# A change to a kernel

A Trainium2 kernel in Tile for eight cores. Each change is traced through the code before it is run; then its result is given, and at the end why.

## The inputs

From the reference program:

~~~python
kernel_name = 'mk_recurrent_d1_jaxref_r4_7fabcd'
_drawn_inputs = setup_float32
def setup_float32(seed: int=0):
    np.random.seed(seed)
    _w = jnp.asarray
    def _L0_attn_setup():
        import jax, jax.numpy as jnp
        import numpy as np
        B, S, D = (4, 512, 256)
        SCALE = 1.0 / np.sqrt(D)
        key = jax.random.key(0)
        k1, k2, k3 = jax.random.split(key, 3)
        x = jax.random.normal(k1, (B, S, D), dtype=jnp.float32)
        bound = 1.0 / np.sqrt(D)
        W_qk = jax.random.uniform(k2, (D, D), minval=-bound, maxval=bound, dtype=jnp.float32)
        W_v = jax.random.uniform(k3, (D, D), minval=-bound, maxval=bound, dtype=jnp.float32)
        alibi_slope = jnp.full((1,), 0.5, dtype=jnp.float32)
        return {'x': x, 'W_qk': W_qk, 'W_v': W_v, 'alibi_slope': alibi_slope}
    _L0_attn_in = _L0_attn_setup()
    def _L0_ffn_setup():
        import math
        import jax, jax.numpy as jnp
        import numpy as np
        B, S, D, F, E = (8, 512, 256, 1024, 8)
        CAPACITY_FACTOR = 1.0
        key = jax.random.key(0)
        k1, k2, k3, k4 = jax.random.split(key, 4)
        x = jax.random.normal(k1, (B, S, D), dtype=jnp.float32)
        Wr = jax.random.normal(k2, (D, E), dtype=jnp.float32) * (1.0 / math.sqrt(D))
        W1 = jax.random.normal(k3, (E, D, F), dtype=jnp.float32) * (1.0 / math.sqrt(D))
        W2 = jax.random.normal(k4, (E, F, D), dtype=jnp.float32) * (1.0 / math.sqrt(F))
        return {'x': x, 'Wr': Wr, 'W1': W1, 'W2': W2}
    _L0_ffn_in = _L0_ffn_setup()
    _d = {'L0_attn_x': _L0_attn_in['x'], 'L0_attn_W_qk': _L0_attn_in['W_qk'], 'L0_attn_W_v': _L0_attn_in['W_v'], 'L0_attn_alibi_slope': _L0_attn_in['alibi_slope'], 'L0_ffn_Wr': _L0_ffn_in['Wr'], 'L0_ffn_W1': _L0_ffn_in['W1'], 'L0_ffn_W2': _L0_ffn_in['W2']}
    _x0 = _d['L0_attn_x']
    _d['L0_attn_x'] = jax.random.normal(jax.random.fold_in(jax.random.key(0), 1), (2, 2048, 256), dtype=_x0.dtype)
    del _x0
    return _d
def setup_float32(seed=0):
    import zlib
    import numpy as np
    out = dict(_drawn_inputs(seed))
    spreads = {}
    factors = {'L0_attn_W_qk': 3.262}
    for name, (base, spread) in spreads.items():
        noise = np.random.default_rng([zlib.crc32(name.encode()), seed]).standard_normal(out[name].shape)
        drawn = base * np.exp(spread * noise) if base else spread * noise
        out[name] = jnp.asarray(drawn.astype(out[name].dtype))
    for name, factor in factors.items():
        out[name] = (out[name] * factor).astype(out[name].dtype)
    return out
def setup_inputs():
    return {k: jnp.asarray(v).astype(jnp.bfloat16) for k, v in setup_float32(0).items()}
~~~

## The kernel

This version passes the check below. Parts that the changes do not touch are left out, as marked.

~~~python
import numpy as np
import concourse.bass as bass
from concourse import mybir
from concourse.libnrt import PhysicalAddress
from concourse.replica_groups import logical_to_physical_core_id, get_dma_mask_from_physical
BF = mybir.dt.bfloat16
F32 = mybir.dt.float32
I32 = mybir.dt.int32
ALU = mybir.AluOpType
ACT = mybir.ActivationFunctionType
AX = mybir.AxisListType
ENG = mybir.EngineType
D = 256
F = 1024
E = 8
CAP = 512
EPS = 1e-5
PHASES = (0, 1, 2, 3)
BANKS = {"b": 3, "t": 2, "m": 2}
DIRECT = (2, 3)
def input_shard_spec():
    ax = ("core_a", "core_b", "hbm")
    return {"L0_ffn_W1": (ax, None, None), "L0_ffn_W2": (ax, None, None)}
def _percore():
    t = np.zeros((8, 8), np.float32)
    for c in range(8):
        t[c, 0] = c - 8
        t[c, 1] = -128 * (c % 4)
        t[c, 2] = c // 4
        t[c, 3:7] = [16 * (c // 4) + 4 * j + c % 4 for j in range(4)]
    return t
class _Plan:
    def __init__(self):
        self.ops, self.writer, self.readers = [], {}, {}
    def __call__(self, engs, fn, r="", w="", dur=0.0, pre=0.0, lat=0.0, ps=None, bias=0.0):
        if isinstance(engs, str):
            engs = {engs: dur}
        r, w = r.split(), w.split()
        i = len(self.ops)
        deps = sorted({p for k in r for p in self.writer[k]})
        self.ops.append(dict(i=i, engs=engs, fn=fn, deps=deps, pre=pre, lat=lat, ps=ps, bias=bias, r=r, w=w))
        for k in r:
            self.readers.setdefault(k, []).append(i)
        for k in w:
            self.writer.setdefault(k, []).append(i)
            if k in ("rxq", "stq"):
                self.writer[k] = [i]
        return i
    def order(self, free, bufs, look=0.08, xlat=0.17, slat=None):
        ops = self.ops
        slat = slat or {}
        n = len(ops)
        succ = [[] for _ in ops]
        for o in ops:
            for d in o["deps"]:
                succ[d].append(o["i"])
        prio = [0.0] * n
        for i in range(n - 1, -1, -1):
            o = ops[i]
            m = min(o["engs"].values())
            prio[i] = m + o["lat"] + o["bias"] + max([prio[s] + ops[s]["pre"] + 0.12 for s in succ[i]] + [0.0])
        end, eng, start = {}, {}, {}
        free = dict(free)
        slots = {t: [0.0] * b for t, b in bufs.items()}
        held = {t: [] for t in bufs}
        todo = set(range(n))
        out = []
        while todo:
            cands = []
            for i in todo:
                o = ops[i]
                if any(d not in end for d in o["deps"]):
                    continue
                slot = 0.0
                if o["ps"]:
                    tag, name = o["ps"]
                    q = held[tag]
                    if len(q) >= bufs[tag]:
                        rs = self.readers.get(q[-bufs[tag]], [])
                        if any(x not in end for x in rs):
                            continue
                        slot = max([end[x] for x in rs]) + xlat
                best = None
                for e, d in o["engs"].items():
                    t = max(free.get(e, 0.0), slot)
                    for p in o["deps"]:
                        t = max(t, end[p] + ops[p]["lat"] + o["pre"] + (xlat if eng[p] != e else slat.get(e, 0.1)))
                    if best is None or t + d < best[0] + best[2]:
                        best = (t, e, d)
                cands.append((best[0], -prio[i], i, best))
            if not cands:
                raise RuntimeError("no operation can start")
            t0 = min(c[0] for c in cands)
            _, _, i, (t, e, d) = min((c for c in cands if c[0] <= t0 + look), key=lambda c: (c[1], c[0]))
            start[i], end[i], eng[i] = t, t + d, e
            free[e] = t + d
            if ops[i]["ps"]:
                held[ops[i]["ps"][0]].append(ops[i]["ps"][1])
            todo.discard(i)
            out.append(i)
        out.sort(key=lambda i: (start[i], i))
        return [(ops[i], eng[i], start[i], end[i]) for i in out]
def kernel(tc, ins, outs):
    nc = tc.nc
    x, out = ins["L0_attn_x"], outs[0]
    xf = x[:, :, :].rearrange("b s d -> (b s) d")
    of = out[:, :, :].rearrange("b s d -> (b s) d")
    pid = nc.sync.partition_id()
    pcore = nc.inline_tensor(_percore(), name="pcore_tab")
    with (
        tc.sbuf_pool(name="sb", bufs=1) as sb,
        tc.tile_pool(name="dr", bufs=1, space=bass.MemoryType.DRAM) as dr,
# ... lines 113 to 116 left out
    ):
        V, S, G, T = nc.vector, nc.scalar, nc.gpsimd, nc.tensor
        eng_of = {"v": V, "s": S, "g": G, "t": T}
        tiles = {}
        def new(name, shape, dtype=F32):
            tiles[name] = sb.tile(shape, dtype, name=name)
            return tiles[name]
        def bank(tag, name, shape, dtype=F32):
            tiles[name] = {"b": pb, "t": pt, "m": pm}[tag].tile(shape, dtype, name=name, tag=tag)
            return tiles[name]
        st_own, em_own = new("st_own", [128, 8]), new("em_own", [128, 4])
        st_all, em_all = new("st_all", [128, 8, 8]), new("em_all", [128, 8, 4])
        fin = [new(f"fin{j}", [128, 8, D], BF) for j in range(4)]
        gbuf = dr.tile([4, 8, 128, D], BF, name="gbuf")
        def iota(t, pattern, mul):
            G.iota(t[:], pattern=pattern, base=0, channel_multiplier=mul, allow_small_or_imprecise_dtypes=True)
        pmi = new("pmi", [128, 128])
        iota(pmi, [[1, 128]], -1)
        iota8 = new("iota8", [128, 8])
# ... lines 136 to 140 left out
        ) as cc:
            sem_e, sem_g, sem_f, sem_s = cc.sems[0], cc.sems[1:5], cc.sems[5:10], cc.sems[10]
            with tc.manual_schedule(engines={ENG.PE, ENG.Activation, ENG.DVE, ENG.Pool}):
# ... lines 144 to 152 left out
                for h in range(2):
                    nc.sync.dma_start(out=xo[h][:], in_=xv[bass.ds(bsel, 1), bass.ds(ksel, 1), :, 2 * h:2 * h + 2].rearrange("b k p j d -> (b k p) j d"))
                pc = new("pc", [128, 8])
                nc.sync.dma_start(out=pc[:], in_=pcore[bass.ds(pid, 1), :].broadcast_to([128, 8]))
                xb = [new(f"xb{c}", [128, 4, D], BF) for c in range(4)]
                xbs = xf[bass.ds(bsel * 2048, 2048), :].rearrange("(c t p) d -> c p t d", t=4, p=128)
                wqk = new("wqk", [128, 2, D], BF)
                w1 = [new(f"w1_{h}", [128, 2, 512], BF) for h in range(2)]
                w1s = ins["L0_ffn_W1"][0, :, :].rearrange("(a p) (h f) -> h p a f", p=128, h=2)
                for h in range(2):
                    nc.sync.dma_start(out=w1[h][:], in_=w1s[h])
                nc.sync.dma_start(out=wqk[:], in_=ins["L0_attn_W_qk"][:, :].rearrange("(a p) e -> p a e", p=128))
                nc.sync.dma_start(out=xb[0][:], in_=xbs[0])
                w2 = new("w2", [128, 8, D], BF)
                wv = new("wv", [128, 2, D], BF)
                warm = new("warm", [128, 512], BF)
                V.memset(warm[:], 0.0)
                wact = new("wact", [128, 2])
                V.memset(wact[:], 1.0)
                S.activation(out=wact[:, 0:1], in_=wact[:, 0:1], func=ACT.Sqrt)
                wp = pw.tile([128, 512], F32, name="wp")
                def keep_clock(n):
                    for _ in range(n):
                        T.matmul(wp[:], lhsT=warm[:, 0:128], rhs=warm[:], start=True, stop=True)
# ... lines 177 to 211 left out
                def centered(dst_ps, w, blk):
                    for a in range(2):
                        T.matmul(dst_ps, lhsT=(cent if a == blk else negj)[:], rhs=w[:, a, :], start=(a == 0), stop=(a == 1))
# ... lines 215 to 225 left out
                sloff = new("sloff", [128, 4])
                V.tensor_scalar(out=sloff[:], in0=offs[:], scalar1=slope[:], scalar2=None, op0=ALU.mult)
                op = _Plan()
                def released(key, at):
                    op("x" + key, None, w=key, dur=0.0, pre=0.0, lat=at)
                for k, at in (("xo0", 3.65), ("xo1", 4.05), ("pc", 4.25), ("w1_0", 5.05), ("w1_1", 5.85), ("wqk", 6.25), ("xb0", 7.05)):
                    released(k, at)
                def affine(e, out_, in_, scale, bias_):
                    if e == "s":
                        S.activation(out=out_, in_=in_, func=ACT.Identity, scale=scale, bias=bias_)
                    else:
                        eng_of[e].tensor_scalar(out=out_, in0=in_, scalar1=scale, scalar2=bias_, op0=ALU.mult, op1=ALU.add)
                def copy(e, out_, in_):
                    if e == "s":
                        S.copy(out_, in_)
                    else:
                        eng_of[e].tensor_copy(out_, in_)
                def evac(src, dst, r, w, shape_view, engs):
                    op(engs, lambda e: copy(e, shape_view(dst), tiles[src][:]), r=r, w=w)
                def transposes(name, src, n, r):
                    def fn(e):
                        ps = bank("t", name, [128, n, 128], BF)
                        for t in range(n):
                            T.transpose(ps[:, t, :], src(t), ident[:])
                    op("t", fn, r=r, w=name, dur=(0.107 if name.startswith("xops") else 0.066) * n, ps=("t", name))
                EV = {"v": 0.33, "s": 0.48}
                xoT = [new(f"xoT{h}", [128, 2, 2, 128], BF) for h in range(2)]
                mvo = new("mvo", [128, 4, 2])
                def stats(t):
                    st = new(f"st{t}", [128, 6])
                    def a(e):
                        V.bn_stats(out=st[:], in_=xown[t])
                    def b(e):
                        V.bn_aggr(out=mvo[:, t, :], in_=st[:])
                    op("v", a, r=f"xo{t // 2}", w=f"st{t}", dur=0.34)
                    op("v", b, r=f"st{t}", w="mvo", dur=0.07)
                for h in range(2):
                    transposes(f"xops{h}", lambda i, h=h: xo[h][:, i % 2, (i // 2) * 128:(i // 2 + 1) * 128], 4, f"xo{h}")
                    op({"s": 0.48}, lambda e, h=h: copy(e, xoT[h][:].rearrange("p a t q -> p (a t) q"), tiles[f"xops{h}"][:]), r=f"xops{h}", w=f"xoT{h}")
                for t in range(4):
                    stats(t)
                def logits(e):
                    lg = bank("m", "lg", [128, 4, E])
                    for j in range(4):
                        for i in range(4):
                            T.matmul(lg[:, j, :], lhsT=xoT[j // 2][:, i // 2, j % 2, :], rhs=(wrh, wrl)[i % 2][:, i // 2, :], start=(i == 0), stop=(i == 3))
                op("t", logits, r="xoT0 xoT1", w="lg", dur=0.52, ps=("m", "lg"))
                rso, nbo = st_own[:, 0:4], st_own[:, 4:8]
                std = new("std", [128, 4])
                op("s", lambda e: S.activation(out=std[:], in_=mvo[:, :, 1], func=ACT.Sqrt, bias=epsb[:]), r="mvo", w="std", dur=0.19)
                op("s", lambda e: S.activation(out=wact[:, 1:2], in_=wact[:, 1:2], func=ACT.Exp), r="std", w="exptab", dur=1.37)
                op("v", lambda e: V.reciprocal(out=rso, in_=std[:]), r="std", w="rso", dur=0.09)
                op("v", lambda e: V.scalar_tensor_tensor(out=nbo, in0=mvo[:, :, 0], scalar=-1.0, in1=rso, op0=ALU.mult, op1=ALU.mult), r="rso mvo", w="nbo", dur=0.07)
                lmx = new("lmx", [128, 4])
                cand = new("cand", [128, 4, E])
                op("v", lambda e: V.tensor_reduce(out=lmx[:], in_=tiles["lg"][:], axis=AX.X, op=ALU.max), r="lg", w="lmx", dur=0.1)
                for j in range(4):
                    op("v", lambda e, j=j: V.scalar_tensor_tensor(out=cand[:, j, :], in0=tiles["lg"][:, j, :], scalar=lmx[:, j:j + 1], in1=iota8[:], op0=ALU.is_equal, op1=ALU.mult), r="lg lmx", w="cand", dur=0.07)
                state = {}
                def argmax(e):
                    state["em"] = V.tensor_reduce(out=em_own[:], in_=cand[:], axis=AX.X, op=ALU.min)
                op("v", argmax, r="cand", w="em", dur=0.1)
                def share(e, all_, own, sem):
                    inc = cc.remote_dma_broadcast_einops(all_[:], own[:], remote_sem=sem, repeat="R p f -> S p R f")
                    cc.wait_inc(sem, inc, acquire=[all_[:]])
                def share_experts(e):
                    share(e, em_all, em_own, sem_e)
                    def after(dma):
                        tc.add_manual_dep(dma.ins, state["em"].ins.name, mybir.DependencyInfo(mybir.DependencyClass.Sync, mybir.DependencyReason.DATA), reason="load behind the exchange")
                    for c in range(1, 4):
                        after(nc.sync.dma_start(out=xb[c][:], in_=xbs[c]))
                    after(nc.sync.dma_start(out=w2[:], in_=ins["L0_ffn_W2"][0, :, :].rearrange("(a p) d -> p a d", p=128)))
                    after(nc.sync.dma_start(out=wv[:], in_=ins["L0_attn_W_v"][:, :].rearrange("(a p) e -> p a e", p=128)))
                op("g", lambda e: share(e, st_all, st_own, sem_s), r="nbo rso", w="sents", dur=0.05)
                op("d", None, r="sents", w="exs", pre=0.25, dur=0.14, lat=0.25)
                op("g", share_experts, r="em sents", w="sent", dur=0.05)
                op("d", None, r="sent", w="ex", pre=0.25, dur=0.14, lat=0.25)
                prev = "ex"
                for k, t in (("xb1", 0.8), ("xb2", 0.8), ("xb3", 0.8), ("w2", 1.6), ("wv", 0.4)):
                    op("d", None, r="sent " + prev, w=k, pre=0.8 if prev == "ex" else -0.7, dur=t, lat=0.75)
                    prev = k
                bias = [new(f"bias{o}", [128, 512]) for o in range(4)]
                for o in range(4):
                    op({"s": 0.71, "v": 0.46, "g": 0.75}, lambda e, o=o: affine(e, bias[o][:], rel[:], slope[:], sloff[:, o:o + 1]), r="em" if o else "", w=f"bias{o}" if o else "braw")
                npc = new("npc", [128, 1])
                pen = new("pen", [128, 512])
# ... lines 312 to 319 left out
                def first_slot(e):
                    T.matmul(bank("b", "bps", [32, 1])[:], lhsT=sc[:, 0:32], rhs=ones[:], start=True, stop=True)
                def column_table(e):
                    ct = bank("b", "ct", [32, 129])
                    T.matmul(ct[:, 128:129], lhsT=m33[:, 0:32], rhs=ones[:], start=True, stop=True)
                    T.matmul(ct[:, 0:128], lhsT=dm[:], rhs=tri[:], start=True, stop=True)
                op("t", first_slot, r="sc", w="bps", dur=0.04, ps=("b", "bps"))
                op("t", column_table, r="m dm", w="ct", dur=0.12, ps=("b", "ct"))
                bnd = new("bnd", [32, 1])
                op("v", lambda e: V.tensor_copy(bnd[:], tiles["bps"][:]), r="bps", w="bnd", dur=0.07)
                op("s", lambda e: S.copy(tab[:, 0:129], tiles["ct"][:]), r="ct", w="tab", dur=0.16)
                ge = [new(f"ge{h}", [32, w_], BF) for h, w_ in ((0, 128), (1, 384))]
                for h, sl, d in ((0, slice(0, 128), 0.14), (1, slice(128, 512), 0.31)):
                    op("v", lambda e, h=h, sl=sl: V.tensor_scalar(out=ge[h][:], in0=iotas[:, sl], scalar1=bnd[:, 0:1], scalar2=None, op0=ALU.is_ge), r="bnd", w=f"ge{h}", dur=d)
                dv = {}
                def slots_0(e):
                    dps = bank("b", "dps0", [128, 1, 130])
                    T.matmul(dps[:, 0, :], lhsT=ge[0][:], rhs=tab[:], start=True, stop=True)
                def slots_1(e):
                    dps = bank("b", "dps1", [128, 3, 130])
                    for t in range(3):
                        T.matmul(dps[:, t, :], lhsT=ge[1][:, t * 128:(t + 1) * 128], rhs=tab[:], start=True, stop=True)
# ... lines 342 to 361 left out
                NO = {"v": 0.26, "s": 0.49, "g": 0.53}
# ... lines 363 to 370 left out
                def query(a):
                    def fn(e):
                        ps = bank("b", f"qps{a}", [128, 512])
                        for kk in range(2):
                            T.matmul(ps[:], lhsT=wqk[:, kk, a * 128:(a + 1) * 128], rhs=xnoT[kk][:].rearrange("p t q -> p (t q)"), start=(kk == 0), stop=(kk == 1))
                    return fn
                for a in range(2):
                    op("t", query(a), r="xnoT0 xnoT1 wqk", w=f"qps{a}", dur=0.5, ps=("b", f"qps{a}"))
                    op({"s": 0.48, "v": 0.6}, lambda e, a=a: S.mul(qT[a][:], tiles[f"qps{a}"][:], 1.0 / 16.0) if e == "s" else V.tensor_scalar(out=qT[a][:], in0=tiles[f"qps{a}"][:], scalar1=1.0 / 16.0, scalar2=None, op0=ALU.mult), r=f"qps{a}", w=f"qT{a}")
                lsh = [new(f"lsh{i}", [128, 4, E]) for i in range(3)]
                hp = new("hp", [128, 4])
                hsum, hinv = new("hsum", [128, 4]), new("hinv", [128, 4])
                op("v", lambda e: V.tensor_tensor(out=lsh[0][:], in0=tiles["lg"][:], in1=lmx[:].unsqueeze(2).broadcast_to([128, 4, E]), op=ALU.subtract), r="lg lmx", w="lsh0", dur=0.1)
                op("v", lambda e: V.tensor_tensor(out=lsh[1][:], in0=lsh[0][:], in1=rso.unsqueeze(2).broadcast_to([128, 4, E]), op=ALU.mult), r="lsh0 rso", w="lsh1", dur=0.1)
                op("s", lambda e: S.activation(out=lsh[2][:], in_=lsh[1][:], func=ACT.Exp), r="lsh1 exptab", w="lsh2", dur=0.12)
                op("v", lambda e: V.tensor_reduce(out=hsum[:], in_=lsh[2][:], axis=AX.X, op=ALU.add), r="lsh2", w="hsum", dur=0.1)
                op("v", lambda e: V.reciprocal(out=hinv[:], in_=hsum[:]), r="hsum", w="hinv", dur=0.09)
                op("v", lambda e: V.scalar_tensor_tensor(out=hp[:], in0=hinv[:], scalar=0.5, in1=rso, op0=ALU.mult, op1=ALU.mult), r="hinv rso", w="hp", dur=0.07)
                s2 = st_all[:].rearrange("p (b k) s -> p b k s", b=2)
                sdf, sst = new("sdf", [128, 4, 8]), new("sst", [128, 4, 8])
# ... lines 391 to 401 left out
                wvT = new("wvT", [128, 2, D], BF)
                transposes("wvps", lambda i: wv[:, i % 2, (i // 2) * 128:(i // 2 + 1) * 128], 4, "wv")
                op(EV, lambda e: copy(e, wvT[:].rearrange("p a (b q) -> p (a b) q", b=2), tiles["wvps"][:]), r="wvps", w="wvT")
                emf, oh, oho = new("emf", [128, 32]), new("oh", [128, E, 32], BF), new("oho", [128, 4, E], BF)
                op({"v": 0.09}, lambda e: V.tensor_copy(emf[:].rearrange("p (b j k) -> p b j k", b=2, j=4), em_v), r="ex", w="emf")
                op({"v": 0.34}, lambda e: V.tensor_tensor(out=oh[:], in0=emf[:].unsqueeze(1).broadcast_to([128, E, 32]), in1=iota8[:].unsqueeze(2).broadcast_to([128, E, 32]), op=ALU.is_equal), r="emf", w="oh")
                op({"v": 0.1}, lambda e: V.tensor_tensor(out=oho[:], in0=em_own[:].unsqueeze(2).broadcast_to([128, 4, E]), in1=iota8[:].unsqueeze(1).broadcast_to([128, 4, E]), op=ALU.is_equal), r="em", w="oho")
                before, e128 = new("before", [32, 4]), new("e128", [128, 4])
                op({"v": 0.07}, lambda e: V.tensor_scalar(out=before[:], in0=pc[0:32, 3:7], scalar1=iota32[:], scalar2=None, op0=ALU.is_gt), r="pc em", w="before")
                op({"v": 0.07}, lambda e: V.tensor_scalar(out=e128[:], in0=em_own[:], scalar1=128.0, scalar2=1024.0, op0=ALU.mult, op1=ALU.add), r="em", w="e128")
                def column_counts(e):
                    cps = bank("m", "cps", [32, E])
                    for q in range(E):
                        T.matmul(cps[:, q:q + 1], lhsT=oh[:, q, :], rhs=ones[:], start=True, stop=True)
# ... lines 416 to 418 left out
                def ranks(e):
                    rk = bank("m", "rk", [128, 4, E])
                    flat = rk[:].rearrange("p j e -> p (j e)")
                    T.matmul(flat, lhsT=strict[:], rhs=oho[:].rearrange("p j e -> p (j e)"), start=True, stop=False)
                    T.matmul(flat, lhsT=ones32[0:32, :], rhs=ccol[:].rearrange("p j e -> p (j e)"), start=False, stop=True)
# ... lines 424 to 438 left out
                def up(t, h):
                    def fn(e):
                        ps = bank("b", f"hps{t}{h}", [128, 4, 128])
                        for fb in range(4):
                            for a in range(2):
                                T.matmul(ps[:, fb, :], lhsT=w1c[h][:, a, fb * 128:(fb + 1) * 128], rhs=xeT[t][:, a, :], start=(a == 0), stop=(a == 1))
                    return fn
                def relu(t, h):
                    def fn(e):
                        if e == "s":
                            S.activation(out=hT[t][h][:], in_=tiles[f"hps{t}{h}"][:], func=ACT.Relu)
                        else:
                            V.tensor_scalar(out=hT[t][h][:], in0=tiles[f"hps{t}{h}"][:], scalar1=0.0, scalar2=None, op0=ALU.max)
                    return fn
                def down(t):
                    def fn(e):
                        ps = bank("m", f"yps{t}", [128, D])
                        for fb in range(8):
                            T.matmul(ps[:], lhsT=hT[t][fb // 4][:, fb % 4, :], rhs=w2[:, fb, :], start=(fb == 0), stop=(fb == 7))
                    return fn
                def send(t):
                    def fn(e):
                        inc = cc.remote_dma_broadcast_einops(gbuf[t], gs[t][:], remote_sem=sem_g[t], repeat="R p f -> S R p f")
                        state[f"sent{t}"] = inc
                    return fn
# ... lines 464 to 473 left out
                def attend_out(j):
                    def project(e):
                        oT = state[f"oT{j}"]
                        ps = bank("m", f"spo{j}", [128, D])
                        for a in range(2):
                            T.matmul(ps[:], lhsT=oT[:, a, :], rhs=wvT[:, a, :], start=(a == 0), stop=(a == 1))
                    op("t", project, r=f"oT{j} wvT" + (f" gg{j}" if j in DIRECT else ""), w=f"spo{j}", dur=0.27, ps=("m", f"spo{j}"))
                sn = [new(f"sn{j}", [128, D], BF) for j in range(4)]
                for j in range(4):
# ... lines 483 to 488 left out
                    def score(c, j=j):
                        def fn(e):
                            ps = bank("b", f"sps{j}{c}", [128, 512])
                            for a in range(2):
                                T.matmul(ps[:], lhsT=qT[a][:, j * 128:(j + 1) * 128], rhs=xnT[c][a][:].rearrange("p t q -> p (t q)"), start=(a == 0), stop=(a == 1))
                        return fn
                    for c in range(nch):
                        op("t", score(c), r=f"qT0 qT1 xnT{c}", w=f"sps{j}{c}", dur=0.52, ps=("b", f"sps{j}{c}"))
                        op("v", lambda e, c=c, j=j, sbf=sbf, mx=mx: V.tensor_tensor_reduce(out=sbf[:, c, :], in0=tiles[f"sps{j}{c}"][:], in1=bias[j - c][:], scale=1.0, scalar=-3.0e38, op0=ALU.add, op1=ALU.max, accum_out=mx[:, c:c + 1]), r=f"sps{j}{c} bias{j - c}", w=f"sbf{j}", dur=0.61)
                    op("v", lambda e, mx=mx, nmx=nmx: V.tensor_reduce(out=nmx[:], in_=mx[:], axis=AX.X, op=ALU.max, negate=True), r=f"sbf{j}", w=f"nmx{j}", dur=0.07)
                    op("s", lambda e, p=p, sbf=sbf, nmx=nmx, l=l: S.activation(out=p[:].rearrange("p a b -> p (a b)"), in_=sbf[:].rearrange("p a b -> p (a b)"), func=ACT.Exp, bias=nmx[:], accum_out=l[:]), r=f"sbf{j} nmx{j} exptab", w=f"p{j}", dur=0.29 + 0.425 * nch)
                    op("v", lambda e, rl=rl, l=l: V.reciprocal(out=rl[:], in_=l[:]), r=f"p{j}", w=f"rl{j}", dur=0.07)
                    op("v", lambda e, rl=rl, rlh=rlh, j=j: V.tensor_tensor(out=rlh[:], in0=rl[:], in1=hp[:, j:j + 1], op=ALU.mult), r=f"rl{j} hp", w=f"rlh{j}", dur=0.07)
                    for c in range(nch):
                        nm = f"pps{j}{c}"
                        transposes(nm, lambda b, p=p, c=c: p[:, 4 * c + b, :], 4, f"p{j}")
                        op(EV, lambda e, pT=pT, c=c, nm=nm: copy(e, pT[:, 4 * c:4 * c + 4, :], tiles[nm][:]), r=nm, w=f"pT{j}")
                    def values(a, j=j, nch=nch, pT=pT):
                        def fn(e):
                            ps = bank("m", f"ops{j}", [128, 2, 128]) if a == 0 else tiles[f"ops{j}"]
                            for kb in range(4 * nch):
                                T.matmul(ps[:, a, :], lhsT=xn[kb // 4][:, kb % 4, a * 128:(a + 1) * 128], rhs=pT[:, kb, :], start=(kb == 0), stop=(kb == 4 * nch - 1))
                        return fn
# ... lines 512 to 515 left out
                    state[f"oT{j}"] = oT
                    state[f"rlh{j}"] = rlh
                    if j not in DIRECT:
                        attend_out(j)
                        op({"s": 0.36, "v": 0.39}, lambda e, j=j, rlh=rlh: S.activation(out=sn[j][:], in_=tiles[f"spo{j}"][:], func=ACT.Copy, scale=rlh[:]) if e == "s" else V.tensor_scalar(out=sn[j][:], in0=tiles[f"spo{j}"][:], scalar1=rlh[:], scalar2=None, op0=ALU.mult), r=f"spo{j} rlh{j}", w=f"sn{j}")
                op.writer["rxq"] = op.writer["stq"] = []
                gflat = gbuf[:].rearrange("t r p d -> (t r p) d")
                def gather(j):
                    def fn(e):
                        if j == PHASES[0]:
                            for t in range(4):
                                cc.wait_inc(sem_g[t], state[f"sent{t}"], acquire=[gbuf[t]])
                        G.indirect_dma_start(out=gt[j][:], out_offset=None, in_=gflat, in_offset=bass.IndirectOffsetOnAxis(ap=cidx[:, j:j + 1], axis=0), oob_is_err=False)
                    return fn
                for i, j in enumerate(PHASES):
                    op("g", gather(j), r="gr0 gr1 gr2 gr3 cidx" + (f" gtq{PHASES[i - 1]}" if i else ""), w=f"gtq{j}", dur=0.96)
                    op("d", None, r=f"gtq{j}", w=f"gt{j}", pre=0.5, dur=0.19, lat=0.75)
                    thn, pr, pr2 = (new(f"{nm}{j}", [128, D], BF) for nm in ("thn", "pr", "prs"))
                    op("s", lambda e, j=j, thn=thn: S.activation(out=thn[:], in_=gt[j][:], func=ACT.Tanh, scale=hp[:, j:j + 1]), r=f"gt{j} hp exptab", w=f"thn{j}", dur=0.4)
                    if j in DIRECT:
                        op("v", lambda e, j=j, thn=thn, pr=pr: V.scalar_tensor_tensor(out=pr[:], in0=thn[:], scalar=1.0, in1=gt[j][:], op0=ALU.add, op1=ALU.mult), r=f"thn{j} gt{j}", w=f"gg{j}", dur=0.34)
                        attend_out(j)
                        op("v", lambda e, j=j, pr=pr, pr2=pr2: V.scalar_tensor_tensor(out=pr2[:], in0=tiles[f"spo{j}"][:], scalar=state[f"rlh{j}"][:], in1=pr[:], op0=ALU.mult, op1=ALU.mult), r=f"spo{j} rlh{j} gg{j}", w=f"prs{j}", dur=0.4)
                    else:
                        op("v", lambda e, j=j, pr=pr: V.tensor_tensor(out=pr[:], in0=sn[j][:], in1=gt[j][:], op=ALU.mult), r=f"sn{j} gt{j}", w=f"pr{j}", dur=0.2)
# ... lines 541 to 543 left out
                    for q in range(2):
                        op("rx", None, r=f"snd{j} rxq", w=f"rxq rx{j}{q}", dur=0.6)
                        op(f"u{j}{q}", None, r=f"rx{j}{q}", w=f"iss{j}{q}", dur=0.7)
                        op("store", None, r=f"iss{j}{q} stq", w=f"stq st{j}{q}", dur=0.63)
                        op(f"e{j}{q}", None, r=f"st{j}{q}", w=f"end{j}{q}", dur=1.3)
                plan = op.order({"t": 4.0, "v": 3.6, "s": 3.6, "g": 3.1, "d": 6.0}, BANKS, slat={"t": 0.0})
                last = 4.0
                for o, e, t0, t1 in plan:
                    if e == "t":
                        gap = t0 - last
                        if t0 < 13.0 and gap > 0.45:
                            keep_clock(int((gap - 0.1) / 0.3))
                        last = t1
                    if o["fn"]:
                        o["fn"](e)
            ov = of.rearrange("(b j k p) d -> j b p k d", b=2, j=4, k=4)
            def pieces(j):
                if j != PHASES[-1]:
                    return [(sem_f[j], slice(0, 128))]
                return [(sem_f[j], slice(0, 64)), (sem_f[4], slice(64, 128))]
            for arm in tc.SwitchCoreId([ENG.Pool, ENG.SP]):
# ... lines 565 to 584 left out
~~~

## The check

Each version is built for the chip and then run in the instruction-level simulator with its race detector on. The run must end, and the outputs must be finite and agree with the reference within bounds. A version can fail by a data race, a semaphore race, a deadlock, NaN or inf, wrong values, a read of memory that it has not written, or a refusal by the build. The simulator fills memory that was never written with NaN and refuses most reads of bytes that still belong to an earlier tile. Tile gives a tile its slot at its first write; tiles of one tag take their slots in the order in which the code first writes them, while other ready work may be reordered; a deadlock over slots is found when the kernel is built. The race detector takes semaphore waits and drains, with what follows from them, as order. Queue order serves between TensorE's matmuls and transposes, except in the row-tile case below; on another engine it does not order a compute instruction's write after an earlier compute instruction's read, whatever the distance. It also counts as data races, when nothing orders them, two engines on one PSUM bank and 32-partition quadrant, reads included; two matmuls from different row tiles of one tiling mode into one bank and quadrant; and two Pool instructions in which different Q7 cores both read or both write the same 16 partitions, the cores being counted from each operand's start partition. A wait on an engine's compute instruction covers its earlier compute instructions. Most reads of SBUF or PSUM bytes last written under another tensor's name are refused, padding included.

## Change 1, to the kernel above

~~~diff
--- before.py
+++ after.py
@@ -15,8 +15,8 @@
 E = 8
 CAP = 512
 EPS = 1e-5
-PHASES = (0, 1, 2, 3)
-BANKS = {"b": 3, "t": 2, "m": 2}
+PHASES = (0, 1, 3, 2)
+BANKS = {'b': 3, 't': 2, 'm': 2}
 DIRECT = (2, 3)
 def input_shard_spec():
     ax = ("core_a", "core_b", "hbm")
@@ -29,6 +29,17 @@
         t[c, 2] = c // 4
         t[c, 3:7] = [16 * (c // 4) + 4 * j + c % 4 for j in range(4)]
     return t
+ORDER = """
+39g 11v 7t 13v 43g 9t 15v 8s 17v 10v 12v 14v 16v k2 19t 18v 20s 21s 23v 27v 24v 25v k1 77t 26v 22v 28v 83v 29g 86s 31g 75t 85g 84v 140v 78s 139v 44v
+81t 40g 76s 101v 46v 79t 102v 82s 137g 47v 48v 87t 105v 103g 80s 49t 138v 89t 50t 104g 51v 88v 90s 142t 52v 111g 53v 113s 54v 91t 143v 112g 106s 114v
+55t 141v 56t 92v 41g 42s 115t 117t 57v 58v 59v 93t 116s 127g 63v 60v 118s 64v 67v 109t 61g 71v 94s 68v 107t 72v 110v 128s 244t 108v 129g 130s 45v 193t
+65g 119s 95v 131t 245v 120s 133t 242t 69g 132v 134s 194v 208t 122s 121g 243v 153t 248t 154s 73g 195v 209v 163t 155t 164s 96v 196s 123t 249v 165t 124v
+156s 167t 166v 97s 157t 265s 168v 183t 173t 206t 184v 174v 158v 185t 207v 169t 186s 197v 210v 98v 211s 99v 187t 100v 170v 198v 175t 171g 188v 125t
+176s 212v 177t 126v 213v 189t 178s 246t 190s 159t 191g 247v 250v 179t 251s 160v 161g 144t 214t 180v 216t 145v 215v 225t 181g 217v 223t 252v 253v 218t
+146v 224v 227t 147v 149v 150v 148v 199t 151v 226v 135t 200s 219t 152v 136v 266g 201t 228v 220s 254t 256t 255v 221t 281g 257v 202t 222s 260t 229v 203v
+230s 261v 258t 296g 204t 259v 205v 262t 312g 268s 269v 231v 232v 283s 270v 233t 284v 235t 271v 234s 285v 263t 236v 298s 286v 299v 237t 264s 314s 238v
+300t 239t 315v 301v 240t 302v 241s 316t 317v 318v
+"""
 class _Plan:
     def __init__(self):
         self.ops, self.writer, self.readers = [], {}, {}
@@ -46,60 +57,6 @@
             if k in ("rxq", "stq"):
                 self.writer[k] = [i]
         return i
-    def order(self, free, bufs, look=0.08, xlat=0.17, slat=None):
-        ops = self.ops
-        slat = slat or {}
-        n = len(ops)
-        succ = [[] for _ in ops]
-        for o in ops:
-            for d in o["deps"]:
-                succ[d].append(o["i"])
-        prio = [0.0] * n
-        for i in range(n - 1, -1, -1):
-            o = ops[i]
-            m = min(o["engs"].values())
-            prio[i] = m + o["lat"] + o["bias"] + max([prio[s] + ops[s]["pre"] + 0.12 for s in succ[i]] + [0.0])
-        end, eng, start = {}, {}, {}
-        free = dict(free)
-        slots = {t: [0.0] * b for t, b in bufs.items()}
-        held = {t: [] for t in bufs}
-        todo = set(range(n))
-        out = []
-        while todo:
-            cands = []
-            for i in todo:
-                o = ops[i]
-                if any(d not in end for d in o["deps"]):
-                    continue
-                slot = 0.0
-                if o["ps"]:
-                    tag, name = o["ps"]
-                    q = held[tag]
-                    if len(q) >= bufs[tag]:
-                        rs = self.readers.get(q[-bufs[tag]], [])
-                        if any(x not in end for x in rs):
-                            continue
-                        slot = max([end[x] for x in rs]) + xlat
-                best = None
-                for e, d in o["engs"].items():
-                    t = max(free.get(e, 0.0), slot)
-                    for p in o["deps"]:
-                        t = max(t, end[p] + ops[p]["lat"] + o["pre"] + (xlat if eng[p] != e else slat.get(e, 0.1)))
-                    if best is None or t + d < best[0] + best[2]:
-                        best = (t, e, d)
-                cands.append((best[0], -prio[i], i, best))
-            if not cands:
-                raise RuntimeError("no operation can start")
-            t0 = min(c[0] for c in cands)
-            _, _, i, (t, e, d) = min((c for c in cands if c[0] <= t0 + look), key=lambda c: (c[1], c[0]))
-            start[i], end[i], eng[i] = t, t + d, e
-            free[e] = t + d
-            if ops[i]["ps"]:
-                held[ops[i]["ps"][0]].append(ops[i]["ps"][1])
-            todo.discard(i)
-            out.append(i)
-        out.sort(key=lambda i: (start[i], i))
-        return [(ops[i], eng[i], start[i], end[i]) for i in out]
 def kernel(tc, ins, outs):
     nc = tc.nc
     x, out = ins["L0_attn_x"], outs[0]
@@ -157,19 +114,19 @@
                 xb = [new(f"xb{c}", [128, 4, D], BF) for c in range(4)]
                 xbs = xf[bass.ds(bsel * 2048, 2048), :].rearrange("(c t p) d -> c p t d", t=4, p=128)
                 wqk = new("wqk", [128, 2, D], BF)
+                nc.sync.dma_start(out=wqk[:], in_=ins["L0_attn_W_qk"][:, :].rearrange("(a p) e -> p a e", p=128))
+                nc.sync.dma_start(out=xb[0][:], in_=xbs[0])
                 w1 = [new(f"w1_{h}", [128, 2, 512], BF) for h in range(2)]
                 w1s = ins["L0_ffn_W1"][0, :, :].rearrange("(a p) (h f) -> h p a f", p=128, h=2)
                 for h in range(2):
                     nc.sync.dma_start(out=w1[h][:], in_=w1s[h])
-                nc.sync.dma_start(out=wqk[:], in_=ins["L0_attn_W_qk"][:, :].rearrange("(a p) e -> p a e", p=128))
-                nc.sync.dma_start(out=xb[0][:], in_=xbs[0])
                 w2 = new("w2", [128, 8, D], BF)
                 wv = new("wv", [128, 2, D], BF)
                 warm = new("warm", [128, 512], BF)
                 V.memset(warm[:], 0.0)
                 wact = new("wact", [128, 2])
                 V.memset(wact[:], 1.0)
-                S.activation(out=wact[:, 0:1], in_=wact[:, 0:1], func=ACT.Sqrt)
+                S.activation(out=wact[:, 0:1], in_=wact[:, 0:1], func=ACT.Ln)
                 wp = pw.tile([128, 512], F32, name="wp")
                 def keep_clock(n):
                     for _ in range(n):
@@ -228,7 +185,7 @@
                 op = _Plan()
                 def released(key, at):
                     op("x" + key, None, w=key, dur=0.0, pre=0.0, lat=at)
-                for k, at in (("xo0", 3.65), ("xo1", 4.05), ("pc", 4.25), ("w1_0", 5.05), ("w1_1", 5.85), ("wqk", 6.25), ("xb0", 7.05)):
+                for k, at in (("xo0", 3.65), ("xo1", 4.05), ("pc", 4.25), ("wqk", 5.05), ("xb0", 5.8), ("w1_0", 6.6), ("w1_1", 7.4)):
                     released(k, at)
                 def affine(e, out_, in_, scale, bias_):
                     if e == "s":
@@ -261,7 +218,7 @@
                     op("v", b, r=f"st{t}", w="mvo", dur=0.07)
                 for h in range(2):
                     transposes(f"xops{h}", lambda i, h=h: xo[h][:, i % 2, (i // 2) * 128:(i // 2 + 1) * 128], 4, f"xo{h}")
-                    op({"s": 0.48}, lambda e, h=h: copy(e, xoT[h][:].rearrange("p a t q -> p (a t) q"), tiles[f"xops{h}"][:]), r=f"xops{h}", w=f"xoT{h}")
+                    op({"s": 0.48, "v": 0.33}, lambda e, h=h: copy(e, xoT[h][:].rearrange("p a t q -> p (a t) q"), tiles[f"xops{h}"][:]), r=f"xops{h}", w=f"xoT{h}")
                 for t in range(4):
                     stats(t)
                 def logits(e):
@@ -271,16 +228,19 @@
                             T.matmul(lg[:, j, :], lhsT=xoT[j // 2][:, i // 2, j % 2, :], rhs=(wrh, wrl)[i % 2][:, i // 2, :], start=(i == 0), stop=(i == 3))
                 op("t", logits, r="xoT0 xoT1", w="lg", dur=0.52, ps=("m", "lg"))
                 rso, nbo = st_own[:, 0:4], st_own[:, 4:8]
-                std = new("std", [128, 4])
-                op("s", lambda e: S.activation(out=std[:], in_=mvo[:, :, 1], func=ACT.Sqrt, bias=epsb[:]), r="mvo", w="std", dur=0.19)
-                op("s", lambda e: S.activation(out=wact[:, 1:2], in_=wact[:, 1:2], func=ACT.Exp), r="std", w="exptab", dur=1.37)
-                op("v", lambda e: V.reciprocal(out=rso, in_=std[:]), r="std", w="rso", dur=0.09)
+                lnv = new("lnv", [128, 4])
+                op("s", lambda e: S.activation(out=lnv[:], in_=mvo[:, :, 1], func=ACT.Ln, bias=epsb[:]), r="mvo", w="lnv", dur=0.19)
+                op("s", lambda e: S.activation(out=rso, in_=lnv[:], func=ACT.Exp, scale=-0.5), r="lnv", w="rso", dur=0.19)
                 op("v", lambda e: V.scalar_tensor_tensor(out=nbo, in0=mvo[:, :, 0], scalar=-1.0, in1=rso, op0=ALU.mult, op1=ALU.mult), r="rso mvo", w="nbo", dur=0.07)
                 lmx = new("lmx", [128, 4])
                 cand = new("cand", [128, 4, E])
                 op("v", lambda e: V.tensor_reduce(out=lmx[:], in_=tiles["lg"][:], axis=AX.X, op=ALU.max), r="lg", w="lmx", dur=0.1)
                 for j in range(4):
-                    op("v", lambda e, j=j: V.scalar_tensor_tensor(out=cand[:, j, :], in0=tiles["lg"][:, j, :], scalar=lmx[:, j:j + 1], in1=iota8[:], op0=ALU.is_equal, op1=ALU.mult), r="lg lmx", w="cand", dur=0.07)
+                    def score_expert(e, j=j):
+                        i = V.scalar_tensor_tensor(out=cand[:, j, :], in0=tiles["lg"][:, j, :], scalar=lmx[:, j:j + 1], in1=iota8[:], op0=ALU.is_equal, op1=ALU.mult)
+                        if j == 0:
+                            state["gate"] = i
+                    op("v", score_expert, r="lg lmx", w=f"cand{j} cand", dur=0.07)
                 state = {}
                 def argmax(e):
                     state["em"] = V.tensor_reduce(out=em_own[:], in_=cand[:], axis=AX.X, op=ALU.min)
@@ -291,18 +251,20 @@
                 def share_experts(e):
                     share(e, em_all, em_own, sem_e)
                     def after(dma):
-                        tc.add_manual_dep(dma.ins, state["em"].ins.name, mybir.DependencyInfo(mybir.DependencyClass.Sync, mybir.DependencyReason.DATA), reason="load behind the exchange")
+                        tc.add_manual_dep(dma.ins, state["gate"].ins.name, mybir.DependencyInfo(mybir.DependencyClass.Sync, mybir.DependencyReason.DATA), reason="load behind the exchange")
                     for c in range(1, 4):
                         after(nc.sync.dma_start(out=xb[c][:], in_=xbs[c]))
+                        if c == 1:
+                            after(nc.sync.dma_start(out=wv[:], in_=ins["L0_attn_W_v"][:, :].rearrange("(a p) e -> p a e", p=128)))
                     after(nc.sync.dma_start(out=w2[:], in_=ins["L0_ffn_W2"][0, :, :].rearrange("(a p) d -> p a d", p=128)))
-                    after(nc.sync.dma_start(out=wv[:], in_=ins["L0_attn_W_v"][:, :].rearrange("(a p) e -> p a e", p=128)))
                 op("g", lambda e: share(e, st_all, st_own, sem_s), r="nbo rso", w="sents", dur=0.05)
                 op("d", None, r="sents", w="exs", pre=0.25, dur=0.14, lat=0.25)
                 op("g", share_experts, r="em sents", w="sent", dur=0.05)
                 op("d", None, r="sent", w="ex", pre=0.25, dur=0.14, lat=0.25)
-                prev = "ex"
-                for k, t in (("xb1", 0.8), ("xb2", 0.8), ("xb3", 0.8), ("w2", 1.6), ("wv", 0.4)):
-                    op("d", None, r="sent " + prev, w=k, pre=0.8 if prev == "ex" else -0.7, dur=t, lat=0.75)
+                op("ug", None, r="cand0", w="ldok", dur=0.86)
+                prev = "ldok ex"
+                for k, t in (("xb1", 0.8), ("wv", 0.4), ("xb2", 0.8), ("xb3", 0.8), ("w2", 1.6)):
+                    op("d", None, r=prev, w=k, pre=-0.17 if k == "xb1" else -0.85, dur=t, lat=0.75)
                     prev = k
                 bias = [new(f"bias{o}", [128, 512]) for o in range(4)]
                 for o in range(4):
@@ -327,7 +289,7 @@
                 op("t", column_table, r="m dm", w="ct", dur=0.12, ps=("b", "ct"))
                 bnd = new("bnd", [32, 1])
                 op("v", lambda e: V.tensor_copy(bnd[:], tiles["bps"][:]), r="bps", w="bnd", dur=0.07)
-                op("s", lambda e: S.copy(tab[:, 0:129], tiles["ct"][:]), r="ct", w="tab", dur=0.16)
+                op({"s": 0.16, "v": 0.14}, lambda e: copy(e, tab[:, 0:129], tiles["ct"][:]), r="ct", w="tab")
                 ge = [new(f"ge{h}", [32, w_], BF) for h, w_ in ((0, 128), (1, 384))]
                 for h, sl, d in ((0, slice(0, 128), 0.14), (1, slice(128, 512), 0.31)):
                     op("v", lambda e, h=h, sl=sl: V.tensor_scalar(out=ge[h][:], in0=iotas[:, sl], scalar1=bnd[:, 0:1], scalar2=None, op0=ALU.is_ge), r="bnd", w=f"ge{h}", dur=d)
@@ -382,7 +344,7 @@
                 hsum, hinv = new("hsum", [128, 4]), new("hinv", [128, 4])
                 op("v", lambda e: V.tensor_tensor(out=lsh[0][:], in0=tiles["lg"][:], in1=lmx[:].unsqueeze(2).broadcast_to([128, 4, E]), op=ALU.subtract), r="lg lmx", w="lsh0", dur=0.1)
                 op("v", lambda e: V.tensor_tensor(out=lsh[1][:], in0=lsh[0][:], in1=rso.unsqueeze(2).broadcast_to([128, 4, E]), op=ALU.mult), r="lsh0 rso", w="lsh1", dur=0.1)
-                op("s", lambda e: S.activation(out=lsh[2][:], in_=lsh[1][:], func=ACT.Exp), r="lsh1 exptab", w="lsh2", dur=0.12)
+                op("s", lambda e: S.activation(out=lsh[2][:], in_=lsh[1][:], func=ACT.Exp), r="lsh1", w="lsh2", dur=0.12)
                 op("v", lambda e: V.tensor_reduce(out=hsum[:], in_=lsh[2][:], axis=AX.X, op=ALU.add), r="lsh2", w="hsum", dur=0.1)
                 op("v", lambda e: V.reciprocal(out=hinv[:], in_=hsum[:]), r="hsum", w="hinv", dur=0.09)
                 op("v", lambda e: V.scalar_tensor_tensor(out=hp[:], in0=hinv[:], scalar=0.5, in1=rso, op0=ALU.mult, op1=ALU.mult), r="hinv rso", w="hp", dur=0.07)
@@ -403,7 +365,7 @@
                 transposes("wvps", lambda i: wv[:, i % 2, (i // 2) * 128:(i // 2 + 1) * 128], 4, "wv")
                 op(EV, lambda e: copy(e, wvT[:].rearrange("p a (b q) -> p (a b) q", b=2), tiles["wvps"][:]), r="wvps", w="wvT")
                 emf, oh, oho = new("emf", [128, 32]), new("oh", [128, E, 32], BF), new("oho", [128, 4, E], BF)
-                op({"v": 0.09}, lambda e: V.tensor_copy(emf[:].rearrange("p (b j k) -> p b j k", b=2, j=4), em_v), r="ex", w="emf")
+                op({"v": 0.09, "g": 0.25}, lambda e: eng_of[e].tensor_copy(emf[:].rearrange("p (b j k) -> p b j k", b=2, j=4), em_v), r="ex", w="emf")
                 op({"v": 0.34}, lambda e: V.tensor_tensor(out=oh[:], in0=emf[:].unsqueeze(1).broadcast_to([128, E, 32]), in1=iota8[:].unsqueeze(2).broadcast_to([128, E, 32]), op=ALU.is_equal), r="emf", w="oh")
                 op({"v": 0.1}, lambda e: V.tensor_tensor(out=oho[:], in0=em_own[:].unsqueeze(2).broadcast_to([128, 4, E]), in1=iota8[:].unsqueeze(1).broadcast_to([128, 4, E]), op=ALU.is_equal), r="em", w="oho")
                 before, e128 = new("before", [32, 4]), new("e128", [128, 4])
@@ -496,7 +458,7 @@
                         op("t", score(c), r=f"qT0 qT1 xnT{c}", w=f"sps{j}{c}", dur=0.52, ps=("b", f"sps{j}{c}"))
                         op("v", lambda e, c=c, j=j, sbf=sbf, mx=mx: V.tensor_tensor_reduce(out=sbf[:, c, :], in0=tiles[f"sps{j}{c}"][:], in1=bias[j - c][:], scale=1.0, scalar=-3.0e38, op0=ALU.add, op1=ALU.max, accum_out=mx[:, c:c + 1]), r=f"sps{j}{c} bias{j - c}", w=f"sbf{j}", dur=0.61)
                     op("v", lambda e, mx=mx, nmx=nmx: V.tensor_reduce(out=nmx[:], in_=mx[:], axis=AX.X, op=ALU.max, negate=True), r=f"sbf{j}", w=f"nmx{j}", dur=0.07)
-                    op("s", lambda e, p=p, sbf=sbf, nmx=nmx, l=l: S.activation(out=p[:].rearrange("p a b -> p (a b)"), in_=sbf[:].rearrange("p a b -> p (a b)"), func=ACT.Exp, bias=nmx[:], accum_out=l[:]), r=f"sbf{j} nmx{j} exptab", w=f"p{j}", dur=0.29 + 0.425 * nch)
+                    op("s", lambda e, p=p, sbf=sbf, nmx=nmx, l=l: S.activation(out=p[:].rearrange("p a b -> p (a b)"), in_=sbf[:].rearrange("p a b -> p (a b)"), func=ACT.Exp, bias=nmx[:], accum_out=l[:]), r=f"sbf{j} nmx{j}", w=f"p{j}", dur=0.29 + 0.425 * nch)
                     op("v", lambda e, rl=rl, l=l: V.reciprocal(out=rl[:], in_=l[:]), r=f"p{j}", w=f"rl{j}", dur=0.07)
                     op("v", lambda e, rl=rl, rlh=rlh, j=j: V.tensor_tensor(out=rlh[:], in0=rl[:], in1=hp[:, j:j + 1], op=ALU.mult), r=f"rl{j} hp", w=f"rlh{j}", dur=0.07)
                     for c in range(nch):
@@ -518,6 +480,7 @@
                     if j not in DIRECT:
                         attend_out(j)
                         op({"s": 0.36, "v": 0.39}, lambda e, j=j, rlh=rlh: S.activation(out=sn[j][:], in_=tiles[f"spo{j}"][:], func=ACT.Copy, scale=rlh[:]) if e == "s" else V.tensor_scalar(out=sn[j][:], in0=tiles[f"spo{j}"][:], scalar1=rlh[:], scalar2=None, op0=ALU.mult), r=f"spo{j} rlh{j}", w=f"sn{j}")
+                op("s", lambda e: S.activation(out=wact[:, 1:2], in_=wact[:, 1:2], func=ACT.Tanh), r="xe0 lsh2", w="tanhtab", dur=1.37)
                 op.writer["rxq"] = op.writer["stq"] = []
                 gflat = gbuf[:].rearrange("t r p d -> (t r p) d")
                 def gather(j):
@@ -531,7 +494,7 @@
                     op("g", gather(j), r="gr0 gr1 gr2 gr3 cidx" + (f" gtq{PHASES[i - 1]}" if i else ""), w=f"gtq{j}", dur=0.96)
                     op("d", None, r=f"gtq{j}", w=f"gt{j}", pre=0.5, dur=0.19, lat=0.75)
                     thn, pr, pr2 = (new(f"{nm}{j}", [128, D], BF) for nm in ("thn", "pr", "prs"))
-                    op("s", lambda e, j=j, thn=thn: S.activation(out=thn[:], in_=gt[j][:], func=ACT.Tanh, scale=hp[:, j:j + 1]), r=f"gt{j} hp exptab", w=f"thn{j}", dur=0.4)
+                    op("s", lambda e, j=j, thn=thn: S.activation(out=thn[:], in_=gt[j][:], func=ACT.Tanh, scale=hp[:, j:j + 1]), r=f"gt{j} hp tanhtab", w=f"thn{j}", dur=0.4)
                     if j in DIRECT:
                         op("v", lambda e, j=j, thn=thn, pr=pr: V.scalar_tensor_tensor(out=pr[:], in0=thn[:], scalar=1.0, in1=gt[j][:], op0=ALU.add, op1=ALU.mult), r=f"thn{j} gt{j}", w=f"gg{j}", dur=0.34)
                         attend_out(j)
@@ -546,16 +509,12 @@
                         op(f"u{j}{q}", None, r=f"rx{j}{q}", w=f"iss{j}{q}", dur=0.7)
                         op("store", None, r=f"iss{j}{q} stq", w=f"stq st{j}{q}", dur=0.63)
                         op(f"e{j}{q}", None, r=f"st{j}{q}", w=f"end{j}{q}", dur=1.3)
-                plan = op.order({"t": 4.0, "v": 3.6, "s": 3.6, "g": 3.1, "d": 6.0}, BANKS, slat={"t": 0.0})
-                last = 4.0
-                for o, e, t0, t1 in plan:
-                    if e == "t":
-                        gap = t0 - last
-                        if t0 < 13.0 and gap > 0.45:
-                            keep_clock(int((gap - 0.1) / 0.3))
-                        last = t1
-                    if o["fn"]:
-                        o["fn"](e)
+                for tok in ORDER.split():
+                    if tok[0] == "k":
+                        keep_clock(int(tok[1:]))
+                        continue
+                    o = op.ops[int(tok[:-1])]
+                    o["fn"](tok[-1])
             ov = of.rearrange("(b j k p) d -> j b p k d", b=2, j=4, k=4)
             def pieces(j):
                 if j != PHASES[-1]:
~~~

### Trace

1. Hunks, in order.
 - `PHASES` becomes (0, 1, 3, 2): gather order, and which j is last for `sem_f[4]`. `BANKS` is unchanged in value.
 - The `ORDER` string is added and `_Plan.order` removed.
 - `wqk` and `xb[0]` loads move ahead of `w1`; the warm-up activation becomes Ln; the `released` times change.
 - The `xoT` copy may run on Vector.
 - `std` and the reciprocal become `lnv` and an Exp into `rso`; the `exptab` op is removed.
 - `score_expert` records `state["gate"]`; loads hang on it; `wv` moves after `xb[1]`; modelling op `ldok` is added.
 - `tab` and `emf` copies gain an engine; `exptab` is dropped from reads; the `tanhtab` op is added; the emission loop now walks `ORDER`.

2. Numbering of ops. `released` gives 0-6 and transposes/copies 7-10. The stats are 11-18 and `logits` is 19. Ln is 20, Exp 21, `nbo` 22, `lmx` 23, cand 24-27 and argmax 28. Next come st share 29, its arrival 30, `share_experts` 31, ex 32, ldok 33, loads 34-38 and biases 39-42. Later anchors fit the letters: `first_slot` 49t, `column_table` 50t, bnd 51v, tab 52v, ge 53/54, slots 55t/56t, queries 91t-94s, lsh/hp 95-100, `wvps` 135t, emf 137g, counts 142t, ranks 144t. The experts start at 153, ten ops each. Attention starts at 193 (j0), 206 (j1), 223 (j2), 242 (j3). tanhtab is 265s; the gathers are 266, 281, 296, 312. The steps 15, 15, 16 match one extra `project` for a DIRECT j. The numbering is consistent with the printed text, though some ops lie in lines left out.

3. Does anything read before its writer is emitted? First trips: 7t, 9t, 8s, 10v precede 19t. 12, 14, 16, 18v precede 20s, then 21s, 22v. 23v precedes 27v, 24v, 25v, 26v, and all four precede 28v. 29g follows 21s and 22v; 31g follows 28v. `state["gate"]` is set at 24v, before 31g reads it. `state = {}` is bound after the loop that defines `score_expert`, but before any fn is called, so the closure resolves.

4. Middle: 137g precedes 138v, 142t, 143v, and 139v and 143v precede 144t. 108v and 110v precede 193t; 92v and 94s precede 244t, as do 116s and 118s. 132v and 134s precede 248t; 124v and 126v precede 246t. Bias readers: 245v uses `bias[2]` (41g), 243v `bias[3]` (42s), 207v `bias[1]` (40g), all emitted earlier. Op 45v comes before 193t; its line is left out. Experts: 156s and 158v precede 159t; 166v and 168v precede 169t; 186s and 188v precede 189t; 176s and 178s precede 179t.

5. End: all sends, 171g, 191g, 161g, 181g, precede 266g, which reads every `state[f"sent{t}"]`. 152v precedes 266g for `cidx`. 264s precedes 300t and 299v precedes 301v. 241s precedes 316t, and 232v precedes 317v. 265s follows 97s and precedes 268s. Ops absent from the list, such as 30, 62, 267, 272 and 273-280, are the `d`, receive and store models where printed. Op 272 (`snd`) is in lines left out; nothing printed says it carries code.

6. Could a PSUM slot close a cycle? A tile's slot is free only after all its readers, so a reader emitted behind the next user on in-order engines could deadlock. Tag m has 2 slots; in `ORDER` they go to 19 lg, 142 cps, 169, 189, 159, 179, 144 rk, 218 ops1, 201 ops0, 221, 204, 262, 300, 239, 316.
 - 169t needs cps free: its reader is 143v, emitted well before.
 - 189t needs 95v; 159t needs 170v; 179t needs 190s; 144t needs 160v, two tokens earlier.
 - 218t needs 180v; 201t needs the rk readers, at most up to 152v, already out. 221t needs 220s, 204t needs 203v, 262t 222s, 300t 205v, 239t 264s, 316t 301v.
 Every reader is earlier.

7. Tag b, 3 slots, from the query on: 49, 50, 91, 55, 56, 93, 244, 193, 242, 208, 248, 155, 165, 157, 167, 206, 185, 187, 175, 177, 246, 225, 223, 227. 55t needs 51v; 56t 52v; 93t 92v; 244t and 193t the `dps` readers, with 57v-60v and 63v-72v all out; 242t 94s; 208t 245v; 248t 194v; 155t 243v; 165t 209v; 157t 249v; 167t 156s; 206t 166v; 185t 158v, the token before it nearly; 187t 168v; 175t 207v; 177t 186s; 246t 188v; 225t 176s; 223t 178s; 227t 247v. The tag of 75-82 (apparently the centred `w1`) is left out; their copies 78s, 76s, 82s, 80s all precede 49t.

8. Tag t, 2 slots: 7, 9, 87, 89, 115, 117, 109, 107, 131, 133, 153, 163, 123, 183, 173, 125, 214, 216, 199, 135, 254, 256, 260, 258, 233, 235, 237. The tight ones: 131t needs 110v, 133t 108v, 163t 134s, 173t 124v, 125t 184v, 199t 215v, 135t 217v, 256t 136v, 260t 255v, 258t 257v, 237t 234s. All are earlier in the string.

9. Is a PSUM bank now read by two engines at once? `xops1` has one reader, 10v; `ct` has one, 52v; `lg` is read by Vector alone. No second reader appears. Within `ops`, the a=0 group ends before the a=1 group starts, so a clear of written-bits harms no open sum.

10. Are new operands legal? `emf` on Pool (137g) reads `em_all` and writes `emf`, both SBUF from partition 0, so each Q7 core keeps its own partitions; Pool itself emitted the wait in 31g. Vector reading bf16 PSUM for `xoT` is allowed by the Trainium skill's PSUM page.

11. Do the values hold? exp(-0.5·ln(var+eps)) equals 1/sqrt(var+eps). The expert choice compares raw `lg`, independent of `rso`, so small table error cannot flip routing. Ln of 1.0 and Tanh of 1.0 on `wact` are finite, after its memset. The ScalarE page says missing sets give garbage but that the back end puts the load in before each activation needing one, so dropping `exptab` alters time only.

12. Do earlier loads race? They write `xb[1..3]`, `wv`, `w2`, fresh tiles whose readers come later in emission; `gate` only releases them sooner than argmax did. Sends precede waits on Pool in the same order on all cores, so the exchange cannot lock. `sem_f[4]` now goes with j=2 through `PHASES[-1]`; the arm that uses it is left out.

13. Weighing: no read before a write, no slot cycle and no new bank sharing was found. The riskiest point is lg's slot, closed by 95v standing before 189t in `ORDER`. What remains is the unseen lines. Forecast: it should pass.

Verdict before the run: it passes the check (chance of passing: 84 in 100).

### Result

The version passed the check.

## Why change 1 passed

A near version read memory that it had not written, or went out of bounds:

~~~text
concourse.bass_interp.WorkerFailure: Worker process crashed during simulation: 2 (exit code 1), 4 (exit code 1), 6 (exit code 1)
Worker 2 raised RuntimeError: Attempt to read data for sbuf tensor fin0_117 (id: 8) accessed memory that's uninitialized
(The other workers' errors are in this exception's `raised`, and on stderr.)
~~~

From that version to this one (the hunks that bear on the fault; 5 others are left out):

~~~diff
--- before.py
+++ after.py
@@ -31,4 +31,13 @@
     return t
 ORDER = """
+39g 11v 7t 13v 43g 9t 15v 8s 17v 10v 12v 14v 16v k2 19t 18v 20s 21s 23v 27v 24v 25v k1 77t 26v 22v 28v 83v 29g 86s 31g 75t 85g 84v 140v 78s 139v 44v
+81t 40g 76s 101v 46v 79t 102v 82s 137g 47v 48v 87t 105v 103g 80s 49t 138v 89t 50t 104g 51v 88v 90s 142t 52v 111g 53v 113s 54v 91t 143v 112g 106s 114v
+55t 141v 56t 92v 41g 42s 115t 117t 57v 58v 59v 93t 116s 127g 63v 60v 118s 64v 67v 109t 61g 71v 94s 68v 107t 72v 110v 128s 244t 108v 129g 130s 45v 193t
+65g 119s 95v 131t 245v 120s 133t 242t 69g 132v 134s 194v 208t 122s 121g 243v 153t 248t 154s 73g 195v 209v 163t 155t 164s 96v 196s 123t 249v 165t 124v
+156s 167t 166v 97s 157t 265s 168v 183t 173t 206t 184v 174v 158v 185t 207v 169t 186s 197v 210v 98v 211s 99v 187t 100v 170v 198v 175t 171g 188v 125t
+176s 212v 177t 126v 213v 189t 178s 246t 190s 159t 191g 247v 250v 179t 251s 160v 161g 144t 214t 180v 216t 145v 215v 225t 181g 217v 223t 252v 253v 218t
+146v 224v 227t 147v 149v 150v 148v 199t 151v 226v 135t 200s 219t 152v 136v 266g 201t 228v 220s 254t 256t 255v 221t 281g 257v 202t 222s 260t 229v 203v
+230s 261v 258t 296g 204t 259v 205v 262t 312g 268s 269v 231v 232v 283s 270v 233t 284v 235t 271v 234s 285v 263t 236v 298s 286v 299v 237t 264s 314s 238v
+300t 239t 315v 301v 240t 302v 241s 316t 317v 318v
 """
 class _Plan:
@@ -49,6 +58,4 @@
                 self.writer[k] = [i]
         return i
-    def order(self, free, bufs):
-        return []
 def kernel(tc, ins, outs):
     nc = tc.nc
@@ -497,5 +510,4 @@
                         op("store", None, r=f"iss{j}{q} stq", w=f"stq st{j}{q}", dur=0.63)
                         op(f"e{j}{q}", None, r=f"st{j}{q}", w=f"end{j}{q}", dur=1.3)
-                op.order({"t": 4.0, "v": 3.6, "s": 3.6, "g": 3.1, "d": 6.0}, BANKS)
                 for tok in ORDER.split():
                     if tok[0] == "k":
~~~

The easiest place to break is the replay loop. The scheduler that gave the loop every planned op is gone, so only what `ORDER` names is built: `o = op.ops[int(tok[:-1])]` and `o["fn"](tok[-1])`. If the token of an op that alone writes an SBUF tile stands behind its reader, or is missing as that of `fin` was in the near version, the tile is still unwritten when it is read. The list keeps it right. The chain ends in the gathers 266g, 281g, 296g, 312g, and each is followed by its Tanh (268s, 283s, 298s, 314s) and its products, such as 269v, 284v, 301v, 317v.

The near version shows what those lines prevent. Its `ORDER` held nothing but a line break and its `order` was `return []`, so `for tok in ORDER.split()` ran no trip: no logits, no gather, no products. The code after the loop still ran. Worker 2 then reported `Attempt to read data for sbuf tensor fin0_117` as uninitialized; workers 4 and 6 crashed too, their messages not shown. The lines that write and read `fin` are left out, so the exact reader is not shown; the output path in the arms is the likely one. The five other hunks are not printed; the heading of the diff counts them as not bearing on the fault.

The deciding rule is the check's: memory never written may as a rule not be read. The code shows that nothing planned was emitted.

On a chip. No chip run of this version is shown, and a pass in the simulator leaves that open.

The trace in hindsight. The forecast was right. Steps 2 to 5 decided it, by matching `ORDER` to the op numbers.

Step 7 is false: "165, 157, 167" should be 165, 167, 157. Hence "157t 249v; 167t 156s" is swapped (167t needs 249v, 157t needs 156s), and "185t 158v" and "187t 168v" are swapped too (185t needs 168v, 187t needs 158v). All still come earlier.

Step 10 is false: "Pool itself emitted the wait in 31g". `cc.wait_inc` executes nothing here; 137g waits because it reads the acquired `em_all`. Step 12's "Sends precede waits on Pool" has the same error.

Numbers from 43 to 152, the `rk` readers and op 272 rested on left-out lines; the pass settles those doubts for the simulator.

To carry over. When a computed schedule is replaced by a fixed list of op numbers, check that the list is complete, that every producer stands before its reader, and that each pool slot's last reader stands before the slot's next writer. An op that the list omits is never built, though code after the loop may still read its result.
